# A change to a kernel

A Trainium2 kernel in raw Bass. Each change is traced through the code before it is run; then its result is given, and at the end why.

## The inputs

The reference program's inputs, by name, type and shape:

~~~text
x: float32 [128, 64, 128]
ctx_1024: float32 [128, 64, 128]
L0_attn_Wq: float32 [128, 128]
L0_attn_bq: float32 [128]
L0_attn_Wk: float32 [128, 128]
L0_attn_bk: float32 [128]
L0_attn_Wv: float32 [128, 128]
L0_attn_bv: float32 [128]
L0_ffn_gate_W: float32 [8, 128]
L0_ffn_w1_e: float32 [8, 128, 512]
L0_ffn_w3_e: float32 [8, 128, 512]
L0_ffn_w2_e: float32 [8, 512, 128]
L0_ffn_w1_s: float32 [8, 128, 64]
L0_ffn_w3_s: float32 [8, 128, 64]
L0_ffn_w2_s: float32 [8, 64, 128]
~~~

## The kernel

This version passes the check below. Parts that the changes do not touch are left out, as marked.

~~~python
from contextlib import ExitStack
import concourse.bass as bass
from concourse import mybir
F32 = mybir.dt.float32
F32R = mybir.dt.float32r
BF16 = mybir.dt.bfloat16
I32 = mybir.dt.int32
U32 = mybir.dt.uint32
ACT = mybir.ActivationFunctionType
ALU = mybir.AluOpType
AX = mybir.AxisListType
ds = bass.ds
P = 128
B, S, D = 128, 64, 128
T = B * S
GT = 4
GN = GT * P
NG = T // GN
NT = T // P
GB = GN // S
E, F, K = 8, 512, 2
FC = F // P
NS, FS = 8, 64
SHARED = E
NB = T * K // P + E
EPS = 1e-5
Q_SCALE = float(D) ** -0.5
X_SCALE = 1.0 / S
ALPHA = 0.5
assert NS * FS == F and 2 * FC == E and NB % 4 == 0 and NG % 2 == 0 and NT <= 256 and 2 * P <= 256 and NB <= 256
class Done:
    def __init__(self, engine, sem, before=0):
        self.engine, self.sem, self.before, self.n = engine, sem, before, 0
    def add(self, instruction):
        self.n += 1
        return instruction.then_inc(self.sem, 1)
    def wait(self):
        self.engine.wait_ge(self.sem, self.before + self.n)
# ... lines 39 to 41 left out
class Turns:
    def __init__(self, engine, sem, name, first):
        self.engine, self.sem, self.count = engine, sem, engine.alloc_register(name)
        engine.reg_mov(self.count, first)
    def wait(self, value):
        if isinstance(value, int):
            self.engine.wait_ge(self.sem, value)
        else:
            self.engine.wait_ge(self.sem, self.engine.snap(self.count))
            self.engine.reg_add(self.count, self.count, 1)
# ... lines 52 to 55 left out
def decoder(nc, x, xT, ctx, ctxT, wqT, bq, wkT, bk, wvT, bv, gwT_in, w1_e, w3_e, w2_e, w1_s, w3_s, w2_s, out):
    stack = ExitStack()
    with stack:
        def sb(name, shape, dt=F32):
            return stack.enter_context(nc.sbuf_tensor(name, shape, dt))
        def sem(name):
            return stack.enter_context(nc.semaphore(name))
# ... lines 63 to 65 left out
        bank = [*low, kv_bank[:, 0, :], kv_bank[:, 1, :], *high]
        x_rows = x.rearrange("b s d -> (b s) d")
        ctx_rows = ctx.rearrange("b s d -> (b s) d")
        out_rows = out.rearrange("b s d -> (b s) d")
        x2_rows = nc.dram_tensor("x2_rows", (T, D), F32, kind="Internal").ap()
        x2T_cols = nc.dram_tensor("x2T_cols", (D, T), F32, kind="Internal").ap()
        y_rows = nc.dram_tensor("y_rows", (T * K + NB * P, D), F32, kind="Internal").ap()
        def group_rows(rows, g):
            return rows[ds(g * GN, GN), :].rearrange("(j p) d -> p j d", p=P)
        w_hi = sb("w_hi", [P, E + 1, 2, F], F32R)
        w_lo = sb("w_lo", [P, E + 1, 2, F], F32R)
        w2 = sb("w2", [P, E + 1, F])
# ... lines 78 to 80 left out
        gates = sb("gates", [P, K, NT])
        src_tab = sb("src_tab", [P, NB], U32)
        dst_tab = sb("dst_tab", [P, NB], U32)
        w_at = sb("w_at", [P, NB], I32)
        minus_half = sb("minus_half", [P, 2 * GT])
# ... lines 86 to 95 left out
        x2_all = sb("x2_all", [P, NT, D])
# ... lines 97 to 99 left out
def attention(nc, sem, bank, m):
# ... lines 101 to 105 left out
    group_rows, x_rows, ctx_rows = m["group_rows"], m["x_rows"], m["ctx_rows"]
    x2_rows, x2T_cols = m["x2_rows"], m["x2T_cols"]
    w_hi, w_lo, w2, ident = m["w_hi"], m["w_lo"], m["w2"], m["ident"]
    top_v, top_i, minus_half = m["top_v"], m["top_i"], m["minus_half"]
    stack = ExitStack()
    with stack:
        def sb(name, shape, dt=F32):
            return stack.enter_context(nc.sbuf_tensor(name, shape, dt))
        def pair(name, shape, dt=F32):
            return [sb(f"{name}{n}", shape, dt) for n in range(2)]
# ... lines 116 to 132 left out
        x2T = pair("x2T", [P, GN])
# ... lines 134 to 150 left out
        st = pair("st", [P, GT, 6])
        mv = [pair(f"mv{n}_", [P, GT, 3]) for n in range(2)]
        ve = [pair(f"ve{n}_", [P, GT]) for n in range(2)]
        rs = [pair(f"rs{n}_", [P, GT]) for n in range(2)]
# ... lines 155 to 158 left out
        x_ld, r_ld, c_ld, w_ld, stored = (sems(f"{n}0 {n}1") for n in ("x_ld", "r_ld", "c_ld", "w_ld", "stored"))
# ... lines 160 to 164 left out
        y_ok, st_ok, mv_ok, ve_ok, rs_ok, moved_ok, xn_ok = (
# ... lines 166 to 171 left out
        def later(g, n):
            return not isinstance(g, int) or g >= n
        def steps(engine, step, first, stages, split=None):
# ... lines 175 to 191 left out
        FIRST, STAGES = 8, 7
        assert FIRST >= STAGES + 1 and FIRST - 1 + STAGES - 1 >= E + 1
        block = stack.enter_context(nc.Block())
        @block.sync
        def _(sp):
# ... lines 197 to 221 left out
            def load(n):
                to = w_in[n % 2]
                if n >= 2:
                    sp.wait_ge(lo_ok, n - 1)
                if n < E:
                    parts = (m["w1_e"][n], m["w3_e"][n])
                else:
                    parts = (m["w1_s"].rearrange("n d f -> d n f"), m["w3_s"].rearrange("n d f -> d n f"))
                for k, part in enumerate(parts):
                    at = to[:, k, :] if n < E else to[:, k, :].rearrange("d (n f) -> d n f", n=NS)
                    sp.dma_start(at, part).then_inc(w_ld[n % 2], 16)
                rows = m["w2_e"][n] if n < E else m["w2_s"].rearrange("n f d -> (n f) d")
                sp.dma_start(w2[:, n, :].rearrange("p (c d) -> p c d", c=FC),
                              rows.rearrange("(c p) d -> p c d", p=P)).then_inc(w2_ld, 16)
# ... lines 236 to 244 left out
        def _(pool):
# ... lines 246 to 287 left out
            def root(n, g, gj, gp):
                pool.wait_ge(ve_ok[n], g + 1)
                nc.gpsimd.tensor_tensor(rs[n][gp][:, :], ve[n][gp][:, :], minus_half[:, 0:GT],
                                        ALU.pow).then_inc(rs_ok[n], 1)
            def normalise(n, g, y, to, gp):
                nc.gpsimd.tensor_tensor(to[:, :, :], y[:, :, :], over(mv[n][gp][:, :, 0], D),
                                        ALU.subtract).then_inc(moved_ok[n], 1)
                pool.wait_ge(rs_ok[n], g + 1)
                pool.wait_ge(moved_ok[n], g + 1)
                nc.gpsimd.tensor_tensor(to[:, :, :], to[:, :, :], over(rs[n][gp][:, :], D),
                                        ALU.mult).then_inc(xn_ok[n], 1)
# ... lines 299 to 306 left out
            def step(at):
                if now := at(0):
                    scale_v(*now)
                if now := at(3):
                    root(1, *now)
                if now := at(0):
                    scale_k(*now)
                if now := at(3):
                    second_norm(*now)
                if now := at(1):
                    root(0, *now)
                if now := at(1):
                    first_norm(*now)
            steps(pool, step, FIRST, STAGES)
        @block.tensor
        def _(pe):
# ... lines 323 to 424 left out
        def _(act):
# ... lines 426 to 434 left out
            def exps(n, e, gp):
                for b in range(GB):
                    col = GT + n * GB + b
                    last = nc.scalar.activation(e[:, b, :], batches(2 + n)[:, b, :], ACT.Exp,
                                                bias=kvbias[:, n, b:b + 1], accum_out=sums[gp][:, col:col + 1])
# ... lines 440 to 481 left out
            def take_x2T(g, gj, gp):
                act.wait_ge(x2T_ps, g + 1)
                if later(g, 2):
                    act.wait_ge(stored[gp], 32 * gj)
                nc.scalar.activation(x2T[gp][:, :], bank[7][:, :], ACT.Copy).then_inc(x2T_ok, 1)
            def step(at):
                if now := at(1):
                    exp_k(*now)
                if now := at(3):
                    take_x1T(*now)
                if now := at(1):
                    take_qT(*now)
                if now := at(0):
                    exp_q(*now)
                if now := at(3):
                    cross_block(*now)
                if now := at(1):
                    take_v(*now)
                if now := at(0):
                    exp_v(*now)
                if now := at(5):
                    take_x2T(*now)
            steps(act, step, FIRST, STAGES, split_hi)
            act.wait_ge(w2_ld, 16 * (E + 1))
        @block.vector
        def _(dve):
# ... lines 508 to 531 left out
            def own_scores(g, gj, gp):
# ... lines 533 to 535 left out
                nc.vector.tensor_tensor(sc_a[:, :, :], tiles(4), across(mask_a[:, :], GT),
                                        ALU.mult).then_inc(sa_ok, 1)
# ... lines 538 to 552 left out
            def stats(n, y, g, gj, gp):
# ... lines 554 to 556 left out
                last.then_inc(st_ok[n], 1)
            def gather(n, g, gj, gp):
                st_turn[n].wait(g + 1)
                for t in range(GT):
                    last = nc.vector.bn_aggr(mv[n][gp][:, t, 0:2], st[n][:, t, :])
                last.then_inc(mv_ok[n], 1)
            def spread(n, g, gj, gp):
                dve.wait_ge(mv_ok[n], g + 1)
                nc.vector.reduce_sum(ve[n][gp][:, :], mv[n][gp][:, :, 1:3], AX.X).then_inc(ve_ok[n], 1)
            def top_values(g, gj, gp):
                if later(g, 1):
                    top_turn.wait(g)
                l_turn.wait(g + 1)
# ... lines 570 to 572 left out
            def top_places(g, gj, gp):
                vs_turn.wait(g + 1)
# ... lines 575 to 577 left out
            def keep_top(g, gj, gp):
# ... lines 579 to 581 left out
                nc.vector.tensor_copy(top_i[:, ds(g * GT, GT), :], ix[:, :, 0:K]).then_inc(top_ok, 1)
            ADD_1, ADD_2, TOP = 2, 3, 6
            st_turn = [Turns(dve, st_ok[n], f"n_st{n}", FIRST + 1 - s) for n, s in enumerate((ADD_1, ADD_2))]
# ... lines 585 to 625 left out
            def split_lo(n):
                dve.wait_ge(hi_ok, n + 1)
                nc.vector.tensor_tensor(w_lo[:, n, :, :], w_in[n % 2][:, :, :], w_hi[:, n, :, :].bitcast(F32),
                                        ALU.subtract).then_inc(lo_ok, 1)
            dve.wait_ge(bhi_ok, 1)
            nc.vector.tensor_tensor(bq_lo[:, :], bq_two[:, :], bq_hi[:, :].bitcast(F32), ALU.subtract).then_inc(blo_ok, 1)
            dve.wait_ge(consts, N_CONSTS)
            dve.wait_ge(blo_ok, 1)
            nc.vector.tensor_scalar(bq_lo[:, :], bq_lo[:, :], ident[0:2, 1:2], None, ALU.mult).then_inc(blo_ok, 1)
            dve.wait_ge(blo_ok, 2)
            nc.vector.scalar_tensor_tensor(bq_hl[0:2, :], bq_hi[:, :].bitcast(F32), ident[0:2, 0:1], bq_lo[:, :],
                                           ALU.mult, ALU.add).then_inc(bhl_ok, 1)
            dve.wait_ge(bkv_in, 32)
# ... lines 639 to 644 stand in the diff
    top_v, top_i, gates = m["top_v"], m["top_i"], m["gates"]
    src_tab, dst_tab, w_at = m["src_tab"], m["dst_tab"], m["w_at"]
    iota_e, before_m, ones_bf, ones_f = m["iota_e"], m["before_m"], m["ones_bf"], m["ones_f"]
    iota_row, iota_blk, first_slot = m["iota_row"], m["iota_blk"], m["first_slot"]
    unused_row, pair_code = m["unused_row"], m["pair_code"]
    stack = ExitStack()
    with stack:
        def sb(name, shape, dt=F32):
# ... lines 653 to 659 stand in the diff
        pick = [sb(f"pick{k}", [P, NT, E]) for k in range(K)]
        both = sb("both", [P, NT, E], BF16)
        cnt = sb("cnt", [P, E])
        cnt_i = [sb(f"cnt_i{n}", [P, E], I32) for n in range(2)]
        padded = sb("padded", [P, E])
        end = sb("end", [P, E])
        start = sb("start", [P, E])
        upto = sb("upto", [P, NT, E])
        pos = [sb(f"pos{n}", [P, NT, E]) for n in range(2)]
        slot = sb("slot", [P, NT, K])
        slot_i = sb("slot_i", [P, NK], I32)
        slot_b = sb("slot_b", [P, NK], I32)
        slot_r = sb("slot_r", [P, NK], I32)
        blk = sb("blk", [P, NK])
        row = sb("row", [P, NK])
        code = sb("code", [P, NK])
        own = [sb(f"own{n}", [P, NB]) for n in range(2)]
        oh_row = [sb(f"oh_row{n}", [P, P], BF16) for n in range(2 * OC)]
        oh_blk = [sb(f"oh_blk{n}", [P, NB], BF16) for n in range(2 * OC)]
        sg = [sb(f"sg{n}", [P, GN]) for n in range(2)]
        hT = [[sb(f"hT{n}_{c}", [P, GN]) for c in range(FC)] for n in range(2)]
        found = sb("found", [P, NB])
        found_i = sb("found_i", [P, NB], I32)
        place = sb("place", [P, NB])
        moved = sb("moved", [P, NB])
        at_i = sb("at_i", [P, NB], I32)
        at_t = sb("at_t", [P, NB], I32)
        at_p = sb("at_p", [P, NB], I32)
        x2T = sb("r_x2T", [P, GN])
        x_hi = [sb(f"r_x_hi{n}", [P, GN], F32R) for n in range(2)]
        x_lo = [sb(f"r_x_lo{n}", [P, GN], F32R) for n in range(2)]
        x_ld = sem("r_x_ld")
        all_ld = sem("r_all_ld")
        x_hi_ok = sem("r_x_hi_ok")
        x_lo_ok = sem("r_x_lo_ok")
        y_ps = sem("r_y_ps")
        exp_in = sem("r_exp_in")
        exp_ok = sem("r_exp_ok")
        both_ok = sem("r_both_ok")
        ranks_ps = sem("r_ranks_ps")
        oh_ok = sem("r_oh_ok")
        oh_used = sem("r_oh_used")
        g_ps = sem("r_g_ps")
        u_ps = sem("r_u_ps")
        sg_ok = sem("r_sg_ok")
        hT_ok = sem("r_hT_ok")
        added = sem("r_added")
        dve_self = sem("r_dve_self")
# ... lines 708 to 725 stand in the diff
                if later(known, 1):
                    sp.wait_ge(x_lo_ok, g)
# ... lines 728 to 733 stand in the diff
                pool.wait_ge(x_hi_ok, g + 1)
# ... lines 735 to 746 stand in the diff
                pe.wait_ge(both_ok, 1)
                flat = both[:, :, :].rearrange("p t e -> p (t e)")
                nc.tensor.matmul(bank[6][:, :], before_m[:, :], flat, start=True, stop=True)
                nc.tensor.matmul(bank[7][:, :], ones_bf[:, :], flat, start=True, stop=True).then_inc(ranks_ps, 1)
            def up(to, k, c, par):
                w = slice(c * P, (c + 1) * P)
                nc.tensor.matmul(to, w_hi[:, SHARED, k, w], x_hi[par][:, :], start=True, stop=False)
                nc.tensor.matmul(to, w_hi[:, SHARED, k, w], x_lo[par][:, :], start=False, stop=False)
                return nc.tensor.matmul(to, w_lo[:, SHARED, k, w], x_hi[par][:, :], start=False, stop=True)
            def down(g, c, par, known):
                pe.wait_ge(hT_ok, g * FC + c + 1)
                if c == 0 and later(known, 2):
                    pe.wait_ge(added, g - 1)
                for t in range(GT):
                    last = nc.tensor.matmul(bank[4 + par][:, t * D:(t + 1) * D], hT[par][c][:, t * P:(t + 1) * P],
                                            w2[:, SHARED, c * D:(c + 1) * D],
                                            start=(c == 0 and t == 0), stop=(c == FC - 1),
                                            skip_group_check=True)
                if c == FC - 1:
                    last.then_inc(y_ps, 1)
            def table_of(g, c, known):
                pe.wait_ge(oh_ok, (g - OG0) * FC + c + 1)
# ... lines 769 to 773 left out
            def step(g, par, known):
                for c in range(FC):
                    n = g * FC + c
                    if c == 0:
                        pe.wait_ge(x_lo_ok, g + 1)
                    if later(known, 1) or c >= 2:
                        pe.wait_ge(sg_ok, n - 1)
                    up(bank[c % 2][:, :], 0, c, par).then_inc(g_ps, 1)
                    if later(known, 1) or c >= 2:
                        pe.wait_ge(hT_ok, n - 1)
                    up(bank[2 + c % 2][:, :], 1, c, par).then_inc(u_ps, 1)
                    if known == 0 and c == 0:
                        ranks()
                    if later(known, 1):
                        down(g - 1, c, 1 - par, None if known is None else known - 1)
                    if paired(known):
# ... lines 790 to 796 stand in the diff
            nc.scalar.activation(e8[:, :, :], e8[:, :, :], ACT.Exp).then_inc(exp_ok, 1)
            def x_high(g, par):
                act.wait_ge(x_ld, 16 * (g + 1))
                nc.scalar.activation(x_hi[par][:, :], x2T[:, :], ACT.Copy).then_inc(x_hi_ok, 1)
            def step(g, par, known):
                for c in range(FC):
                    n = g * FC + c
                    act.wait_ge(g_ps, n + 1)
# ... lines 805 to 811 stand in the diff
        @block.vector
        def _(dve):
            c_ = Done(dve, dve_self)
            shift = P.bit_length() - 1
            for k in range(K):
                c_.add(nc.vector.tensor_tensor(pick[k][:, :, :], across(iota_e[:, :], NT), over(top_i[:, :, k], E),
                                               ALU.is_equal))
            c_.wait()
            nc.vector.tensor_tensor(both[:, :, :], pick[0][:, :, :], pick[1][:, :, :], ALU.add).then_inc(both_ok, 1)
            def place_of(n):
                if n == 0:
                    dve.wait_ge(ranks_ps, 1)
                    c_.link(nc.vector.reduce_sum(cnt[:, :], table(bank[7]).rearrange("p t e -> p e t"), AX.X))
                    c_.link(nc.vector.tensor_scalar(cnt_i[0][:, :], cnt[:, :], float(P - 1), None, ALU.add))
                    c_.link(nc.vector.tensor_scalar(cnt_i[1][:, :], cnt_i[0][:, :], shift, shift,
# ... lines 827 to 835 left out
                if n == 2:
                    c_.wait()
# ... lines 838 to 843 left out
                if n == 5:
# ... lines 845 to 849 left out
                    c_.wait()
                    c_.add(nc.vector.tensor_copy(blk[:, :], slot_b[:, :]))
                    c_.add(nc.vector.tensor_copy(row[:, :], slot_r[:, :]))
                    c_.wait()
            def one_hots(g, c, known):
                if known is None or (known, c) >= (OG0, 2):
                    dve.wait_ge(oh_used, (g - OG0) * FC + c - 1)
# ... lines 857 to 863 left out
            def look_back(n):
                if n == 0:
                    dve.wait_ge(oh_used, NK // OC)
# ... lines 867 to 875 left out
                if n == 2:
                    c_.wait()
# ... lines 878 to 881 left out
                if n == 3:
                    c_.wait()
                    c_.add(nc.vector.tensor_tensor(src_tab[:, :], at_t[:, :], at_p[:, :], ALU.add))
            def add_shared(g, par):
                dve.wait_ge(all_ld, 16 * (g + 1))
                dve.wait_ge(y_ps, g + 1)
                at = x2_all[:, ds(g * GT, GT), :].rearrange("p t d -> p (t d)")
                nc.vector.scalar_tensor_tensor(at, bank[4 + par][:, :], ALPHA / NS, at, ALU.mult,
                                               ALU.add).then_inc(added, 1)
            def aside(n):
                if n == 0:
                    dve.wait_ge(exp_ok, 1)
                    c_.add(nc.vector.reduce_sum(den[:, :], e8[:, :, :], AX.X))
                if n == 1:
                    c_.wait()
                    c_.add(nc.vector.reciprocal(rden[:, :], den[:, :]))
                    c_.add(nc.vector.memset(own[0][:, :], 0.0))
                if n == 2:
                    c_.wait()
                    for k in range(K):
                        c_.add(nc.vector.scalar_tensor_tensor(gates[:, k, :], rden[:, :], 1.0 - ALPHA, e8[:, :, k],
                                                              ALU.mult, ALU.mult))
                if n >= 1:
                    e = n - 1
                    c_.wait()
                    c_.add(nc.vector.scalar_tensor_tensor(own[(e + 1) % 2][:, :], first_slot[:, :], end[:, e:e + 1],
                                                          own[e % 2][:, :], ALU.is_ge, ALU.add))
            def step(g, par, known):
                for c in range(FC):
                    n = g * FC + c
                    if paired(known):
                        one_hots(g, c, known)
                    dve.wait_ge(sg_ok, n + 1)
                    dve.wait_ge(u_ps, n + 1)
                    if c == 0 and later(known, 2):
                        dve.wait_ge(y_ps, g - 1)
                    nc.vector.tensor_tensor(hT[par][c][:, :], sg[c % 2][:, :], bank[2 + c % 2][:, :],
                                            ALU.mult).then_inc(hT_ok, 1)
                    if known is not None and known < 2:
# ... lines 921 to 934 stand in the diff
    src_tab, dst_tab, w_at = m["src_tab"], m["dst_tab"], m["w_at"]
    x2_rows, y_rows = m["x2_rows"], m["y_rows"]
    stack = ExitStack()
    with stack:
        def sb(name, shape, dt=F32):
            return stack.enter_context(nc.sbuf_tensor(name, shape, dt))
        R = 4
        src = [sb(f"src{n}", [P, 1], U32) for n in range(R)]
        dst = [sb(f"dst{n}", [P, 1], U32) for n in range(R)]
        xg = [sb(f"xg{n}", [P, D]) for n in range(R)]
        y = [sb(f"e_y{n}", [P, D]) for n in range(R)]
        x_hi = [sb(f"e_x_hi{n}", [P, P], F32R) for n in range(2)]
        x_lo = [sb(f"e_x_lo{n}", [P, P], F32R) for n in range(2)]
        sg = [sb(f"e_sg{n}", [P, F]) for n in range(2)]
        h = [sb(f"e_h{n}", [P, F]) for n in range(2)]
        hT = [sb(f"e_hT{n}", [P, F]) for n in range(2)]
# ... lines 951 to 954 left out
        x_hi_ok = sem("e_x_hi_ok")
        x_lo_ok = sem("e_x_lo_ok")
        g_ps = sem("e_g_ps")
        u_ps = sem("e_u_ps")
        sg_ok = sem("e_sg_ok")
        h_ok = sem("e_h_ok")
        hT_ps = sem("e_hT_ps")
        hT_ok = sem("e_hT_ok")
        y_ps = sem("e_y_ps")
        y_ok = sem("e_y_ok")
        block = stack.enter_context(nc.Block())
# ... lines 966 to 974 left out
        def _(pool):
            src_turn = Turns(pool, src_ok, "n_src", 2 * R + 5 + 1)
            y_turn = Turns(pool, y_ok, "n_y", 2 * R - 3 + 1)
            def gather(b, r):
                src_turn.wait(b + 1)
# ... lines 980 to 982 left out
            def scatter(b, r):
                y_turn.wait(b + 1)
# ... lines 985 to 988 left out
            def step(b, j, r, inner=False):
                if inner or b >= 3:
                    scatter(b - 3, (r - 3) % R)
                if inner or b + 5 < NB:
                    gather(b + 5, (r + 5) % R)
# ... lines 994 to 997 left out
        def _(pe):
# ... lines 999 to 1010 left out
            def transpose_x(b, j, r):
                if not isinstance(b, int) or b >= 1:
                    pe.wait_ge(x_lo_ok, b)
# ... lines 1014 to 1018 left out
            def step(b, j, r, inner=False):
                par, other = r % 2, 1 - r % 2
                if inner or b < NB:
                    at = weights_at(at_reg, par)
                    pe.wait_ge(x_lo_ok, b + 1)
                    x = (x_hi[par][:, :], x_lo[par][:, :])
                    if inner or b >= 2:
                        pe.wait_ge(sg_ok, b - 1)
                    product(bank[par][:, :], x, at * 2).then_inc(g_ps, 1)
                    if inner or b >= 2:
                        pe.wait_ge(h_ok, b - 1)
                    product(bank[2 + par][:, :], x, at * 2 + F).then_inc(u_ps, 1)
# ... lines 1031 to 1040 left out
                if inner or 2 <= b <= NB + 1:
                    before = weights_at(w2_at_reg, par)
                    pe.wait_ge(hT_ok, b - 1)
# ... lines 1044 to 1049 left out
                    last.then_inc(y_ps, 1)
# ... lines 1051 to 1054 left out
        def _(act):
            def x_high(b, par):
                act.wait_ge(xT_ps, b + 1)
                nc.scalar.activation(x_hi[par][:, :], bank[7][:, 0:P], ACT.Copy).then_inc(x_hi_ok, 1)
            for b in range(2):
                x_high(b, b)
            def step(b, j, r, inner=False):
                par, other = r % 2, 1 - r % 2
                if inner or b < NB:
                    act.wait_ge(g_ps, b + 1)
                    if inner or b >= 2:
                        act.wait_ge(h_ok, b - 1)
                    nc.scalar.activation(sg[par][:, :], bank[par][:, :], ACT.Silu).then_inc(sg_ok, 1)
                if inner or b + 2 < NB:
                    x_high(b + 2, par)
                if inner or 1 <= b <= NB:
                    act.wait_ge(hT_ps, b)
                    nc.scalar.activation(hT[other][:, :], bank[4 + other][:, :], ACT.Copy).then_inc(hT_ok, 1)
            steps(act, step)
        @block.vector
        def _(dve):
            def stage(b, r):
                nc.vector.tensor_copy(src[r][:, :], src_tab[:, ds(b, 1)]).then_inc(src_ok, 1)
            def take_x(b, par):
                dve.wait_ge(x_hi_ok, b + 1)
                nc.vector.tensor_tensor(x_lo[par][:, :], bank[7][:, 0:P], x_hi[par][:, :].bitcast(F32),
                                        ALU.subtract).then_inc(x_lo_ok, 1)
# ... lines 1082 to 1086 left out
            def step(b, j, r, inner=False):
                par, other = r % 2, 1 - r % 2
                if inner or b >= 3:
                    dve.wait_ge(y_ps, b - 2)
# ... lines 1091 to 1093 left out
                    nc.vector.tensor_copy(dst[at][:, :], dst_tab[:, ds(b - 3, 1)])
                    nc.vector.tensor_copy(y[at][:, :], bank[6][:, 0:D]).then_inc(y_ok, 1)
                if inner or b < NB:
                    dve.wait_ge(sg_ok, b + 1)
                    dve.wait_ge(u_ps, b + 1)
                    nc.vector.tensor_tensor(h[par][:, :], sg[par][:, :], bank[2 + par][:, :],
                                            ALU.mult).then_inc(h_ok, 1)
                if inner or b + 2 < NB:
                    take_x(b + 2, par)
                if inner or b + 5 < NB:
                    stage(b + 5, (r + 1) % R)
# ... lines 1105 to 1118 stand in the diff
        z = ring("z", [P, GT, D])
        mv = ring("f_mv", [P, GT, 2])
        ve = ring("f_ve", [P, GT])
        rs = ring("f_rs", [P, GT])
        shift = ring("f_shift", [P, GT])
        first = pair("first", [P, GT, D])
# ... lines 1125 to 1248 stand in the diff
        "L0_ffn_gate_W", "L0_ffn_w1_e", "L0_ffn_w3_e", "L0_ffn_w2_e", "L0_ffn_w1_s", "L0_ffn_w3_s", "L0_ffn_w2_s"]
def kernel(**inputs):
    import numpy as _np
    import concourse.bacc as _bacc
    from concourse import mybir as _mybir
    from concourse.bass_utils import run_bass_kernel_spmd as _run
    nc = _bacc.Bacc("TRN2", target_bir_lowering=False, num_devices=1)
    arrays, args = {}, []
    def laid_out(name):
        if name in _TOKENS_LAST:
            return inputs[_TOKENS_LAST[name]].reshape(T, D).T
        return inputs[name].T if name in _TRANSPOSED else inputs[name]
    for name in _INS:
        a = _np.ascontiguousarray(laid_out(name))
        arrays[f"in_{name}_dram"] = a
        args.append(nc.dram_tensor(f"in_{name}_dram", a.shape, _mybir.dt.from_np(a.dtype), kind="ExternalInput").ap())
    out = nc.dram_tensor("out_0_dram", (B, S, D), _mybir.dt.float32, kind="ExternalOutput").ap()
# ... lines 1266 to 1268 left out
~~~

## The check

Each version is built for the chip and then run in the instruction-level simulator with its race detector on. The run must end, and the outputs must be finite and agree with the reference within bounds. A version can fail by a data race, a semaphore race, a deadlock, NaN or inf, wrong values, a read of memory that it has not written, or a refusal by the build. The simulator fills memory that was never written with NaN and refuses most reads of bytes that still belong to an earlier tile.

## Change 1, to the kernel above

~~~diff
--- before.py
+++ after.py
@@ -639,6 +639,7 @@
             steps(dve, step, FIRST, STAGES, split_lo)
 N_CONSTS = 14
 CODE_0 = 70 * P
+EARLY = 10
 def routing(nc, sem, bank, m):
     w_hi, w_lo, w2 = m["w_hi"], m["w_lo"], m["w2"]
     x2_all, x2_rows, x2T_cols, group_rows = m["x2_all"], m["x2_rows"], m["x2T_cols"], m["group_rows"]
@@ -653,7 +654,8 @@
             return stack.enter_context(nc.sbuf_tensor(name, shape, dt))
         NK = NT * K
         OC = 4
-        OG0, OG1 = 2, 2 + NK // (OC * FC)
+        OG0 = 2
+        assert (EARLY - OG0) * FC * OC == NK
         e8 = sb("e8", [P, NT, 8])
         den = sb("den", [P, NT])
         rden = sb("rden", [P, NT])
@@ -708,18 +710,18 @@
         def table(ap):
             return ap[:, :].rearrange("p (t e) -> p t e", e=E)
         block = stack.enter_context(nc.Block())
-        def groups(engine, step):
+        def groups(engine, step, stop=EARLY):
             for g in range(4):
                 step(g, g % 2, g)
-            with engine.Fori(2, OG1 // 2) as j:
+            with engine.Fori(2, EARLY // 2 - 1) as j:
                 for par in range(2):
                     step(j * 2 + par, par, None)
-            for g in range(OG1, NG):
+            for g in range(EARLY - 2, stop):
                 step(g, g % 2, g)
         def later(known, n):
             return known is None or known >= n
         def paired(known):
-            return known is None or OG0 <= known < OG1
+            return known is None or known >= OG0
         @block.sync
         def _(sp):
             def step(g, par, known):
@@ -728,6 +730,9 @@
                 sp.dma_start(x2T[:, :], x2T_cols[:, ds(g * GN, GN)]).then_inc(x_ld, 16)
                 sp.dma_start(x2_all[:, ds(g * GT, GT), :], group_rows(x2_rows, g)).then_inc(all_ld, 16)
             groups(sp, step)
+            for g in range(EARLY, NG):
+                sp.dma_start(x2_all[:, ds(g * GT, GT), :], group_rows(x2_rows, g)).then_inc(all_ld, 16)
+            sp.wait_ge(all_ld, 16 * NG)
         @block.gpsimd
         def _(pool):
             def x_low(g, par):
@@ -735,12 +740,11 @@
                 nc.gpsimd.tensor_tensor(x_lo[par][:, :], x2T[:, :], x_hi[par][:, :].bitcast(F32),
                                         ALU.subtract).then_inc(x_lo_ok, 1)
             def step(g, par, known):
-                if known is None or known + 1 < NG:
-                    x_low(g + 1, 1 - par)
+                x_low(g + 1, 1 - par)
             nc.gpsimd.tensor_tensor(e8[:, :, :], top_v[:, :, :], over(top_v[:, :, 0], 8),
                                     ALU.subtract).then_inc(exp_in, 1)
             x_low(0, 0)
-            groups(pool, step)
+            groups(pool, step, EARLY - 1)
         @block.tensor
         def _(pe):
             def ranks():
@@ -790,7 +794,7 @@
                         table_of(g, c, known)
             groups(pe, step)
             for c in range(FC):
-                down(NG - 1, c, 1, NG - 1)
+                down(EARLY - 1, c, 1, EARLY - 1)
         @block.scalar
         def _(act):
             act.wait_ge(exp_in, 1)
@@ -805,7 +809,7 @@
                     if later(known, 1) or c >= 2:
                         act.wait_ge(hT_ok, n - 1)
                     nc.scalar.activation(sg[c % 2][:, :], bank[c % 2][:, :], ACT.Silu).then_inc(sg_ok, 1)
-                    if c == 1 and (known is None or known + 1 < NG):
+                    if c == 1 and (known is None or known + 1 < EARLY):
                         x_high(g + 1, 1 - par)
             x_high(0, 0)
             groups(act, step)
@@ -921,14 +925,15 @@
                         place_of(known * FC + c)
                     if c == 1 and later(known, 2):
                         add_shared(g - 2, par)
-                    if known is not None and known == OG1:
-                        look_back(c)
-                    if known is not None and known >= NG - 2:
-                        aside((known - NG + 2) * FC + c)
+                    if known in (2, 3):
+                        aside((known - 2) * FC + c)
+                    if known == 4 - 1 and c == FC - 1:
+                        c_.wait()
+                        c_.add(nc.vector.tensor_scalar(w_at[:, :], own[(E - 1) % 2][:, :], float(F), None, ALU.mult))
             groups(dve, step)
-            c_.wait()
-            c_.add(nc.vector.tensor_scalar(w_at[:, :], own[(E - 1) % 2][:, :], float(F), None, ALU.mult))
-            for g in range(NG - 2, NG):
+            for n in range(FC):
+                look_back(n)
+            for g in range(EARLY - 2, EARLY):
                 add_shared(g, g % 2)
 def experts(nc, sem, bank, m):
     w_hi, w_lo, w2, ident = m["w_hi"], m["w_lo"], m["w2"], m["ident"]
@@ -1105,14 +1110,17 @@
             steps(dve, step)
 def combine(nc, sem, bank, m):
     x2_all, gates, minus_half, y_rows, out_rows = m["x2_all"], m["gates"], m["minus_half"], m["y_rows"], m["out_rows"]
-    group_rows = m["group_rows"]
+    group_rows, x2T_cols = m["group_rows"], m["x2T_cols"]
+    w_hi, w_lo, w2 = m["w_hi"], m["w_lo"], m["w2"]
     stack = ExitStack()
     with stack:
         def sb(name, shape, dt=F32):
             return stack.enter_context(nc.sbuf_tensor(name, shape, dt))
-        def pair(name, shape):
-            return [sb(f"{name}{n}", shape) for n in range(2)]
         R = 4
+        LATE = NG - EARLY
+        NC = LATE * FC
+        def pair(name, shape, dt=F32):
+            return [sb(f"{name}{n}", shape, dt) for n in range(2)]
         def ring(name, shape):
             return [sb(f"{name}{n}", shape) for n in range(R)]
         yk = ring("yk", [P, GT, K, D])
@@ -1125,124 +1133,198 @@
         part = pair("part", [P, GT, D])
         st = pair("f_st", [P, GT, 6])
         res = pair("res", [P, GT, D])
+        x2T = pair("f_x2T", [P, GN])
+        x_hi = pair("f_x_hi", [P, GN], F32R)
+        x_lo = pair("f_x_lo", [P, GN], F32R)
+        sg = pair("f_sg", [P, GN])
+        hT = [[sb(f"f_hT{n}_{c}", [P, GN]) for c in range(FC)] for n in range(2)]
         y_ld = [sem(f"f_y_ld{n}") for n in range(R)]
         stored = [sem(f"f_stored{n}") for n in range(2)]
+        x_ld = [sem(f"f_x_ld{n}") for n in range(2)]
         first_ok, part_ok, z_ok, st_ok, mv_ok, ve_ok, rs_ok, shift_ok, res_ok = (
             sem(f"f_{n}") for n in "first_ok part_ok z_ok st_ok mv_ok ve_ok rs_ok shift_ok res_ok".split())
+        x_hi_ok, x_lo_ok, g_ps, u_ps, sg_ok, hT_ok, y_ps, added = (
+            sem(f"f_{n}") for n in "x_hi_ok x_lo_ok g_ps u_ps sg_ok hT_ok y_ps added".split())
         block = stack.enter_context(nc.Block())
-        def groups(engine, step):
-            for g in range(R):
-                step(g, 0, g)
-            with engine.Fori(1, NG // R) as j:
-                for r in range(R):
-                    step(j * R + r, j, r)
-        def later(g, n):
-            return not isinstance(g, int) or g >= n
         @block.sync
         def _(sp):
-            def load(g, r):
-                sp.dma_start(yk[r][:, :, :, :].rearrange("p t k d -> p (t k) d"),
+            def load_x(i):
+                if i >= 2:
+                    sp.wait_ge(x_lo_ok, i - 1)
+                sp.dma_start(x2T[i % 2][:, :], x2T_cols[:, ds((EARLY + i) * GN, GN)]).then_inc(x_ld[i % 2], 16)
+            def load(g):
+                if g >= R:
+                    sp.wait_ge(part_ok, g - R + 1)
+                sp.dma_start(yk[g % R][:, :, :, :].rearrange("p t k d -> p (t k) d"),
                              y_rows[ds(g * GN * K, GN * K), :].rearrange("(n p) d -> p n d", p=P)
-                             ).then_inc(y_ld[r], 16)
-            def store(g, par):
+                             ).then_inc(y_ld[g % R], 16)
+            def store(g):
                 sp.wait_ge(res_ok, g + 1)
-                sp.dma_start(group_rows(out_rows, g), res[par][:, :, :]).then_inc(stored[par], 16)
+                sp.dma_start(group_rows(out_rows, g), res[g % 2][:, :, :]).then_inc(stored[g % 2], 16)
             LAG = R + 2
-            for g in range(R):
-                load(g, g)
-            for g in range(R, 2 * R):
-                sp.wait_ge(part_ok, g - R + 1)
-                load(g, g % R)
+            load_x(0)
+            load(0)
+            load_x(1)
+            for g in range(1, NG + LAG):
+                if g < NG:
+                    load(g)
+                if g >= R and g % 2 == 0 and g // 2 < LATE:
+                    load_x(g // 2)
                 if g >= LAG:
-                    store(g - LAG, (g - LAG) % 2)
-            with sp.Fori(2, NG // R) as j:
-                for r in range(R):
-                    g = j * R + r
-                    sp.wait_ge(part_ok, g - R + 1)
-                    load(g, r)
-                    store(g - LAG, (r - LAG) % 2)
-            for g in range(NG - LAG, NG):
-                store(g, g % 2)
+                    store(g - LAG)
             for n in range(2):
                 sp.wait_ge(stored[n], 16 * (NG // 2))
+        @block.tensor
+        def _(pe):
+            def up(to, k, c, i):
+                w = slice(c * P, (c + 1) * P)
+                nc.tensor.matmul(to, w_hi[:, SHARED, k, w], x_hi[i % 2][:, :], start=True, stop=False)
+                nc.tensor.matmul(to, w_hi[:, SHARED, k, w], x_lo[i % 2][:, :], start=False, stop=False)
+                return nc.tensor.matmul(to, w_lo[:, SHARED, k, w], x_hi[i % 2][:, :], start=False, stop=True)
+            def down(i, c):
+                pe.wait_ge(hT_ok, i * FC + c + 1)
+                if c == 0 and i >= 2:
+                    pe.wait_ge(added, i - 1)
+                for t in range(GT):
+                    last = nc.tensor.matmul(bank[4 + i % 2][:, t * D:(t + 1) * D],
+                                            hT[i % 2][c][:, t * P:(t + 1) * P],
+                                            w2[:, SHARED, c * D:(c + 1) * D],
+                                            start=(c == 0 and t == 0), stop=(c == FC - 1), skip_group_check=True)
+                if c == FC - 1:
+                    last.then_inc(y_ps, 1)
+            for i in range(LATE):
+                for c in range(FC):
+                    n = i * FC + c
+                    if c == 0:
+                        pe.wait_ge(x_lo_ok, i + 1)
+                    if n >= 2:
+                        pe.wait_ge(sg_ok, n - 1)
+                    up(bank[c % 2][:, :], 0, c, i).then_inc(g_ps, 1)
+                    if n >= 2:
+                        pe.wait_ge(hT_ok, n - 1)
+                    up(bank[2 + c % 2][:, :], 1, c, i).then_inc(u_ps, 1)
+                    if i >= 1:
+                        down(i - 1, c)
+            for c in range(FC):
+                down(LATE - 1, c)
         @block.scalar
         def _(act):
-            def normalise(g, r):
+            def x_high(i):
+                act.wait_ge(x_ld[i % 2], 16 * (i // 2 + 1))
+                nc.scalar.activation(x_hi[i % 2][:, :], x2T[i % 2][:, :], ACT.Copy).then_inc(x_hi_ok, 1)
+            def silu(n):
+                act.wait_ge(g_ps, n + 1)
+                if n >= 2:
+                    act.wait_ge(hT_ok, n - 1)
+                nc.scalar.activation(sg[n % 2][:, :], bank[n % 2][:, :], ACT.Silu).then_inc(sg_ok, 1)
+            def gate(g):
+                act.wait_ge(y_ld[g % R], 16 * (g // R + 1))
+                if g >= 2:
+                    act.wait_ge(part_ok, g - 1)
+                for t in range(GT):
+                    last = nc.scalar.activation(first[g % 2][:, t, :], yk[g % R][:, t, 0, :], ACT.Copy,
+                                                scale=gates[:, 0, g * GT + t:g * GT + t + 1])
+                last.then_inc(first_ok, 1)
+            def normalise(g):
                 act.wait_ge(shift_ok, g + 1)
-                if later(g, 2):
-                    act.wait_ge(stored[r % 2], stores_before(g, r))
-                for t in range(GT):
-                    last = nc.scalar.activation(res[r % 2][:, t, :], z[r][:, t, :], ACT.Identity,
-                                                bias=shift[r][:, t:t + 1], scale=rs[r][:, t:t + 1])
+                if g >= 2:
+                    act.wait_ge(stored[g % 2], 16 * (g // 2))
+                for t in range(GT):
+                    last = nc.scalar.activation(res[g % 2][:, t, :], z[g % R][:, t, :], ACT.Identity,
+                                                bias=shift[g % R][:, t:t + 1], scale=rs[g % R][:, t:t + 1])
                 last.then_inc(res_ok, 1)
-            def stores_before(g, r):
-                return 16 * (g // 2) if isinstance(g, int) else 8 * (g - r % 2)
-            def step(g, j, r):
-                act.wait_ge(y_ld[r], 16 * (j + 1))
-                if later(g, 2):
-                    act.wait_ge(part_ok, g - 1)
-                for t in range(GT):
-                    last = nc.scalar.activation(first[r % 2][:, t, :], yk[r][:, t, 0, :], ACT.Copy,
-                                                scale=gates[:, 0, ds(g * GT + t, 1)])
-                last.then_inc(first_ok, 1)
-                if later(g, 3):
-                    normalise(g - 3, (r - 3) % R)
-            groups(act, step)
-            for g in range(NG - 3, NG):
-                normalise(g, g % R)
+            x_high(0)
+            for g in range(NG + 3):
+                if 2 * g < NC:
+                    silu(2 * g)
+                if g < NG:
+                    gate(g)
+                if 2 * g + 1 < NC:
+                    silu(2 * g + 1)
+                if g % 2 == 0 and g // 2 + 1 < LATE:
+                    x_high(g // 2 + 1)
+                if g >= 3:
+                    normalise(g - 3)
         @block.vector
         def _(dve):
-            st_turn = Turns(dve, st_ok, "n_f_st", R)
-            def spreads(g, r):
+            def hidden(n):
+                dve.wait_ge(sg_ok, n + 1)
+                dve.wait_ge(u_ps, n + 1)
+                if n % FC == 0 and n >= 2 * FC:
+                    dve.wait_ge(y_ps, n // FC - 1)
+                nc.vector.tensor_tensor(hT[n // FC % 2][n % FC][:, :], sg[n % 2][:, :], bank[2 + n % 2][:, :],
+                                        ALU.mult).then_inc(hT_ok, 1)
+            def add_shared(i):
+                dve.wait_ge(y_ps, i + 1)
+                at = x2_all[:, (EARLY + i) * GT:(EARLY + i + 1) * GT, :].rearrange("p t d -> p (t d)")
+                nc.vector.scalar_tensor_tensor(at, bank[4 + i % 2][:, :], ALPHA / NS, at, ALU.mult,
+                                               ALU.add).then_inc(added, 1)
+            def second(g):
+                dve.wait_ge(first_ok, g + 1)
+                for t in range(GT):
+                    last = nc.vector.scalar_tensor_tensor(part[g % 2][:, t, :], yk[g % R][:, t, 1, :],
+                                                          gates[:, 1, g * GT + t:g * GT + t + 1],
+                                                          first[g % 2][:, t, :], ALU.mult, ALU.add)
+                last.then_inc(part_ok, 1)
+            def total(g):
+                if g >= 4:
+                    dve.wait_ge(res_ok, g - 3)
+                if g >= EARLY:
+                    dve.wait_ge(added, g - EARLY + 1)
+                dve.wait_ge(part_ok, g + 1)
+                nc.vector.tensor_tensor(z[g % R][:, :, :], part[g % 2][:, :, :],
+                                        x2_all[:, g * GT:(g + 1) * GT, :], ALU.add).then_inc(z_ok, 1)
+            def spreads(g):
                 dve.wait_ge(z_ok, g + 1)
                 for t in range(GT):
-                    last = nc.vector.bn_stats(st[r % 2][:, t, :], z[r][:, t, :])
+                    last = nc.vector.bn_stats(st[g % 2][:, t, :], z[g % R][:, t, :])
                 last.then_inc(st_ok, 1)
-            def shifts(g, r):
+            def moments(g):
+                dve.wait_ge(st_ok, g + 1)
+                for t in range(GT):
+                    last = nc.vector.bn_aggr(mv[g % R][:, t, :], st[g % 2][:, t, :])
+                last.then_inc(mv_ok, 1)
+            def variances(g):
+                dve.wait_ge(mv_ok, g + 1)
+                nc.vector.tensor_scalar(ve[g % R][:, :], mv[g % R][:, :, 1], EPS, None, ALU.add).then_inc(ve_ok, 1)
+            def shifts(g):
                 dve.wait_ge(rs_ok, g + 1)
-                nc.vector.scalar_tensor_tensor(shift[r][:, :], mv[r][:, :, 0], -1.0, rs[r][:, :],
+                nc.vector.scalar_tensor_tensor(shift[g % R][:, :], mv[g % R][:, :, 0], -1.0, rs[g % R][:, :],
                                                ALU.mult, ALU.mult).then_inc(shift_ok, 1)
-            def moments(g, r):
-                st_turn.wait(g + 1)
-                for t in range(GT):
-                    last = nc.vector.bn_aggr(mv[r][:, t, :], st[r % 2][:, t, :])
-                last.then_inc(mv_ok, 1)
-            def variances(g, r):
-                dve.wait_ge(mv_ok, g + 1)
-                nc.vector.tensor_scalar(ve[r][:, :], mv[r][:, :, 1], EPS, None, ALU.add).then_inc(ve_ok, 1)
-            def step(g, j, r):
-                dve.wait_ge(first_ok, g + 1)
-                for t in range(GT):
-                    last = nc.vector.scalar_tensor_tensor(part[r % 2][:, t, :], yk[r][:, t, 1, :],
-                                                          gates[:, 1, ds(g * GT + t, 1)], first[r % 2][:, t, :],
-                                                          ALU.mult, ALU.add)
-                last.then_inc(part_ok, 1)
-                if later(g, 1):
-                    spreads(g - 1, (r - 1) % R)
-                if later(g, 2):
-                    shifts(g - 2, (r - 2) % R)
-                if later(g, 4):
-                    dve.wait_ge(res_ok, g - 3)
-                dve.wait_ge(part_ok, g + 1)
-                nc.vector.tensor_tensor(z[r][:, :, :], part[r % 2][:, :, :], x2_all[:, ds(g * GT, GT), :],
-                                        ALU.add).then_inc(z_ok, 1)
-                if later(g, 1):
-                    moments(g - 1, (r - 1) % R)
-                    variances(g - 1, (r - 1) % R)
-            groups(dve, step)
-            last = NG - 1
-            spreads(last, last % R)
-            moments(last, last % R)
-            variances(last, last % R)
-            shifts(last - 1, (last - 1) % R)
-            shifts(last, last % R)
+            for g in range(NG + 2):
+                if 2 * g < NC:
+                    hidden(2 * g)
+                if g < NG:
+                    second(g)
+                if 1 <= g <= NG:
+                    spreads(g - 1)
+                if g >= 2:
+                    shifts(g - 2)
+                if 2 * g + 1 < NC:
+                    hidden(2 * g + 1)
+                if g >= 4 and g % 2 == 0 and g // 2 - 2 < LATE:
+                    add_shared(g // 2 - 2)
+                if g < NG:
+                    total(g)
+                if 1 <= g <= NG:
+                    moments(g - 1)
+                    variances(g - 1)
         @block.gpsimd
         def _(pool):
-            def step(g, j, r):
+            def x_low(i):
+                pool.wait_ge(x_hi_ok, i + 1)
+                nc.gpsimd.tensor_tensor(x_lo[i % 2][:, :], x2T[i % 2][:, :], x_hi[i % 2][:, :].bitcast(F32),
+                                        ALU.subtract).then_inc(x_lo_ok, 1)
+            def root(g):
                 pool.wait_ge(ve_ok, g + 1)
-                nc.gpsimd.tensor_tensor(rs[r][:, :], ve[r][:, :], minus_half[:, 0:GT],
+                nc.gpsimd.tensor_tensor(rs[g % R][:, :], ve[g % R][:, :], minus_half[:, 0:GT],
                                         ALU.pow).then_inc(rs_ok, 1)
-            groups(pool, step)
+            x_low(0)
+            for g in range(NG + 1):
+                if g % 2 == 0 and g // 2 + 1 < LATE:
+                    x_low(g // 2 + 1)
+                if g >= 1:
+                    root(g - 1)
 _TOKENS_LAST = {"xT": "x", "ctxT": "ctx_1024"}
 _TRANSPOSED = ("L0_attn_Wq", "L0_attn_Wk", "L0_attn_Wv", "L0_ffn_gate_W")
 _INS = ["x", "xT", "ctx_1024", "ctxT", "L0_attn_Wq", "L0_attn_bq", "L0_attn_Wk", "L0_attn_bk", "L0_attn_Wv", "L0_attn_bv",
~~~

### Trace

1. Hunks in order.
- `EARLY = 10` is added.
- `OG1` is removed, and an assert on `EARLY`, `OG0`, `NK` is added.
- Routing `groups` gets static g 0..3, `Fori(2, 4)` for g 4..7, and a static tail from 8 to `stop`; `paired` loses its upper bound.
- Routing SP gets six extra `x2_all` loads on `all_ld` and a final wait.
- Routing Pool: `x_low(g + 1)` is unconditional, with `stop = 9`.
- Routing PE: the last `down` is for group 9.
- Routing ACT: `x_high` is bounded by `EARLY`.
- Routing DVE: `aside` moves to known 2 and 3, `w_at` to known 3 with c 3, `look_back` to after the loop, and `add_shared` ends at 8 and 9.
- Combine gains `x2T`, `x_hi`, `x_lo`, `sg`, `hT`, banks 0 to 5 and ten semaphores, computes the shared expert for groups 10..15, and unrolls all its loops.

2. Constants. T = 8192, GN = 512, NG = 16, NT = 64, NK = 128, FC = 4, OC = 4. The assert gives (10 − 2)·4·4 = 128, which holds. The old `OG1` was 2 + 128/16 = 10, so the paired groups are still 2..9. LATE = 6 and NC = 24.

3. Routing counts. Each engine runs g 0..9, and Pool runs 0..8, so `x_low` and `x_high` both cover 0..9. DVE adds groups 0..7 in the loop and 8, 9 after it. `look_back(0)` waits for `oh_used >= 32`, and PE runs `table_of` 8·4 = 32 times. The counts agree.

4. Is `end` written before `aside` reads it? `place_of(known * FC + c)` runs n 0..7 in groups 0 and 1, and the printed stages reach n == 5. The line that writes `end` is left out. `aside(1)` begins with `c_.wait()` in group 2, after those stages. `aside(1..7)` handles e 0..6 and ends in `own[1]`, which is `own[(E - 1) % 2]`; `w_at` reads it after `c_.wait()`. Closed.

5. Does the `Done` count survive the `Fori`? The last `c_.add` before the loop is `w_at`, and `c_.wait` uses absolute Python counts. The printed loop body makes no `c_` call with `known` None; the body of `one_hots` is left out. `look_back` continues after the loop with correct totals.

6. `all_ld` in routing. `add_shared(g)` has `dve.wait_ge(all_ld, 16 * (g + 1))`, and every `x2_all` load increments this one semaphore. The Trainium skill, DMA: Bandwidth & Descriptors, states that with two DMAs in flight on one semaphore a count can be filled by the later DMA's early engine completions, and that HWDGE completion is not FIFO per issuing engine. The question is which loads may be in flight when each wait passes.

7. In-loop loads. Load g is issued after `sp.wait_ge(x_lo_ok, g)`. That wait orders the load after `x_low(g − 1)`, and hence after the `x_ld` load of g − 1. It does not wait on any `all_ld` completion. The wait in `add_shared(g − 2)` sits in step g, c 1. By then loads g − 1 and g have been issued. Load g + 1 needs `x_low(g)`, which PE already waited on in step g, so it may be issued too. In the passing version the threshold for group g − 2 is therefore crossed with up to three later loads issued, throttled by a whole group of compute each. That spacing exists for loads 0..9 only.

8. New loads. Loads 10..15 are issued directly after load 9, with no wait between them. Load 9 needs `x_lo_ok >= 9`, given by `x_low(8)`, which follows `x_high(8)` in ACT step 7, c 1.
- `add_shared(5)` runs in DVE step 7, c 1, and waits for 96.
- `add_shared(6)` in step 8 waits for 112, and `add_shared(7)` in step 9 waits for 128.
- `add_shared(8)` and `add_shared(9)` wait for 144 and 160.

From mid step 7, loads 9..15 can add 7·16 = 112 counts. The wait for 160 can then be met by increments of loads 10..15 while load 9 is incomplete. No printed line orders those six increments against that wait, so different increments can meet it. The final `sp.wait_ge(all_ld, 256)` protects only combine.

9. Weighing step 8 against step 7. The unchanged code also lets later loads fill the count, for example load g + 1 against the wait for group g − 2, and it passes. The change enlarges the set of unordered increments from three loads to as many as nine, but does not create a new kind of hazard. All these loads are 128-partition transfers on the SP queue, spread over all 16 engines. The skill page states that each engine's increment is a strongly ordered write landing after that engine's earlier writes, yet engines progress independently, so the sum is still not a proof. In time, each waited load is issued at least two groups of matmuls before its wait. The suspicion stays open; the Trainium skill does not say how the detector attributes such counts.

10. Combine, x path. `load_x(i)` uses the per-slot `x_ld[i % 2]`, after `x_lo_ok >= i − 1`, which also covers `x_high(i − 2)`. SP loads i = 2..5 at g 4, 6, 8, 10. ACT runs `x_high(i)` at g = 2(i − 1), so `x_high(2)` runs at ACT g 2 and needs SP to pass `load(4)`, which waits for `part_ok >= 1`. That comes from `second(0)`, after `hidden(0)` and `gate(0)`, so it is reachable. `x_high(5)` at ACT g 8 needs SP g 10. There `load(10)` needs `second(6)`, and the earlier stores 0..3 need `normalise(3)` at ACT g 6. No cycle forms.

11. Is `x_hi[0]` overwritten while PE reads it? `x_high(2)` has only the `x_ld` wait. It follows `silu(5)`, which waited for `g_ps >= 6`. PE issues all matmuls of i = 0 that read `x_hi[0]` before chunk 5, and the Trainium skill, TensorE: Matmul & The Clock Gate, states that matmuls finish in program order. `x_low(2)` inherits this order through `x_hi_ok`. Closed.

12. PSUM and `hT`.
- Bank n % 2 is rewritten after `sg_ok >= n − 1`, and bank 2 + n % 2 after `hT_ok >= n − 1`.
- `down(i)` waits for `added >= i − 1`.
- `hidden(8)` waits for `y_ps >= 1`, which comes from `down(0, 3)` after chunk 7.
- `add_shared(0)` runs at DVE g 4, after `hidden(9)`. PE needs it at `down(2, 0)`, after chunk 12, which is later.
- `add_shared(5)` runs at g 14 and `total(15)` waits for `added >= 6`; `total(10)` needs only 1.
- In `down`, one `start` clears the bank's bits, so the other column groups overwrite on their first write.

13. DVE chain. The order within a step matches the old one. `total` keeps `res_ok >= g − 3`. `second(g)` rewrites `part` after `spreads(g − 2)` waited on `z_ok`. `shifts(15)` runs at g 17, and `root(g − 1)` needs `variances(g − 1)` from DVE step g. Pool's `x_low(5)` at g 8 precedes `root(7)`, and `normalise(5)` follows `x_high(5)`, so no cycle forms.

14. Space. Persistent: 72 + 18 + 32 = 122 KiB plus unprinted tensors. Combine: `yk` 16, `z` 8, three pairs 12, new 16 + 16, total 68 KiB. Routing holds about 56 KiB, so the headroom is smaller now. The total of about 190 KiB plus unprinted tensors cannot be formed exactly.

15. Forecast. No fault is certain. The open risk is the `all_ld` burst of step 8, then space. The riskiest new access, `x_high(2)` over `x_hi[0]`, is closed by `act.wait_ge(g_ps, n + 1)`. A pass is the likeliest result.

Verdict before the run: it passes the check (chance of passing: 66 in 100).

### Result

The version failed with a semaphore race.

~~~text
SemaphoreRace: DVE (I-4145) waits for semaphore $167 r_all_ld >= 160, which can be met by SP (I-2521) (incremented it to 160) and also by SP (I-2527) (incremented it to 256): on hardware the wait may pass after either.
~~~

## Trying a fix

Step 8 found it: `add_shared(9)` waits for `r_all_ld >= 160`, which load 9 should complete, but loads 10..15, up to 256, are issued with no wait behind it. They must be ordered after the 160 counted increments; a wait on SP before their loop supplies that.

~~~diff
--- before.py
+++ after.py
@@ -731,4 +731,5 @@
                 sp.dma_start(x2_all[:, ds(g * GT, GT), :], group_rows(x2_rows, g)).then_inc(all_ld, 16)
             groups(sp, step)
+            sp.wait_ge(all_ld, 16 * EARLY)
             for g in range(EARLY, NG):
                 sp.dma_start(x2_all[:, ds(g * GT, GT), :], group_rows(x2_rows, g)).then_inc(all_ld, 16)
~~~

SP now issues loads 10..15 only after loads 0..9 have completed, so their increments follow every increment that the DVE waits up to 160 count. The new wait depends only on DMAs already issued, so it adds no cycle, and it takes no space or semaphore. The per-slot counts in `combine` look closed. A second fault in `combine` or in a left-out line remains the main risk. Chance of passing: 84 in 100.

The patched version passed the check.

The run confirms that the wait cures this fault and that it hid no second one this check reports, though the patched version was not run on a chip. The cause's "They must be ordered" is too strong: a second semaphore for loads 10..15, with its own final wait, would also do. The patch gives up the overlap of those loads with the tail of loads 0..9.

## Why change 1 failed

By the Trainium skill, DMA: Bandwidth & Descriptors, later loads' per-engine increments can fill a shared count. Before, the `x2T` load g + 1 followed `x2_all` load g on the same 16 engines, and each engine's increment lands only after that engine's earlier writes, so its `x_ld` wait, inherited by DVE through `x_lo_ok` and `u_ps`, covered load g. The last group's wait was the final total; now group 9 has neither. A chip could read stale rows of `x2_all` (not run).

The trace in hindsight. Step 8 had the fault: "The wait for 160 can then be met by increments of loads 10..15 while load 9 is incomplete." Step 9 played it down, though it left the suspicion open: the change "does not create a new kind of hazard". It assumed, without checking, that the passing kernel's waits were equally exposed.

The slip begins in step 7, which stopped at "It does not wait on any `all_ld` completion". The next question was which later wait proves an `x2_all` load complete; asked of group 9, it finds nothing. The removed `for g in range(NG - 2, NG)` had ended on the full total.

Step 9's "as many as nine" is ten for `add_shared(5)` (loads 6..15), though that wait is covered. The "three" of steps 7 and 9 is four: `x_high(g + 1)` in ACT step g, c 1, and then `x_low(g + 1)` may run before the wait of `add_shared(g - 2)` passes, so load g + 2 may be issued too.

Step 15 named the burst as the open risk and still called a pass the likeliest result. The space worry of step 14 was unfounded: the patched version allocates the same tensors and passed.

To carry over. When a change appends DMAs to a semaphore or shortens the loop that waits on it, check each wait below the new final total: either another chain already proves the counted loads complete, or the appended DMAs get a wait before them or a semaphore of their own, or the wait is raised to the new final total. The last group may have no such chain.
